# A change to a kernel

A Trainium2 kernel in raw Bass. Each change is traced through the code before it is run; then its result is given, and at the end why.

## The inputs

From the reference program:

~~~python
kernel_name = 'mk_seq_postln_d1_jaxref_r4_5e6651'
_drawn_inputs = setup_inputs
def setup_inputs(seed: int=0):
    np.random.seed(seed)
    _w = jnp.asarray
    def _L0_attn_setup():
        import math
        import jax, jax.numpy as jnp
        import numpy as np
        B, S, DIM, HEADS = (1, 512, 256, 16)
        HEAD_DIM = DIM // HEADS
        key = jax.random.key(seed)
        ks = jax.random.split(key, 6)
        scale = DIM ** (-0.5)
        x = jax.random.normal(ks[0], (B, S, DIM), jnp.float32)
        wq = jax.random.normal(ks[1], (DIM, DIM), jnp.float32) * scale
        wk = jax.random.normal(ks[2], (DIM, DIM), jnp.float32) * scale
        wv = jax.random.normal(ks[3], (DIM, DIM), jnp.float32) * scale
        wo = jax.random.normal(ks[4], (DIM, DIM), jnp.float32) * scale
        pope_bias = -jax.random.uniform(ks[5], (HEADS, HEAD_DIM), jnp.float32) * 3.0
        return {'x': x, 'wq': wq, 'wk': wk, 'wv': wv, 'wo': wo, 'pope_bias': pope_bias}
    _L0_attn_in = _L0_attn_setup()
    def _L0_ffn_setup():
        import math
        import jax, jax.numpy as jnp
        import numpy as np
        D_MODEL = 256
        D_HIDDEN = 1024
        N_EXPERTS = 8
        TOP_K = 2
        CAPACITY_FACTOR = 1.25
        key = jax.random.key(seed)
        ks = jax.random.split(key, 8)
        s = 0.02
        x = jax.random.normal(ks[0], (4, 512, D_MODEL), dtype=jnp.float32)
        router_w = jax.random.normal(ks[1], (D_MODEL, N_EXPERTS), dtype=jnp.float32) * s
        router_b = jnp.zeros((N_EXPERTS,), dtype=jnp.float32)
        w1 = jax.random.normal(ks[2], (N_EXPERTS, D_MODEL, D_HIDDEN), dtype=jnp.float32) * s
        b1 = jnp.zeros((N_EXPERTS, D_HIDDEN), dtype=jnp.float32)
        w2 = jax.random.normal(ks[3], (N_EXPERTS, D_HIDDEN, D_MODEL), dtype=jnp.float32) * s
        b2 = jnp.zeros((N_EXPERTS, D_MODEL), dtype=jnp.float32)
        return {'x': x, 'router_w': router_w, 'router_b': router_b, 'w1': w1, 'b1': b1, 'w2': w2, 'b2': b2}
    _L0_ffn_in = _L0_ffn_setup()
    _d = {'L0_attn_x': _L0_attn_in['x'], 'L0_attn_wq': _L0_attn_in['wq'], 'L0_attn_wk': _L0_attn_in['wk'], 'L0_attn_wv': _L0_attn_in['wv'], 'L0_attn_wo': _L0_attn_in['wo'], 'L0_attn_pope_bias': _L0_attn_in['pope_bias'], 'L0_ffn_router_w': _L0_ffn_in['router_w'], 'L0_ffn_router_b': _L0_ffn_in['router_b'], 'L0_ffn_w1': _L0_ffn_in['w1'], 'L0_ffn_b1': _L0_ffn_in['b1'], 'L0_ffn_w2': _L0_ffn_in['w2'], 'L0_ffn_b2': _L0_ffn_in['b2']}
    _x0 = _d['L0_attn_x']
    _d['L0_attn_x'] = jax.random.normal(jax.random.fold_in(jax.random.key(seed), 1), (4, 1024, 256), dtype=_x0.dtype)
    del _x0
    return _d
def setup_inputs(seed=0):
    import zlib
    import numpy as np
    out = dict(_drawn_inputs(seed))
    spreads = {'L0_ffn_router_b': (0.0, 0.473), 'L0_ffn_b1': (0.0, 0.8), 'L0_ffn_b2': (0.0, 0.4)}
    factors = {}
    for name, (base, spread) in spreads.items():
        noise = np.random.default_rng([zlib.crc32(name.encode()), seed]).standard_normal(out[name].shape)
        drawn = base * np.exp(spread * noise) if base else spread * noise
        out[name] = jnp.asarray(drawn.astype(out[name].dtype))
    for name, factor in factors.items():
        out[name] = (out[name] * factor).astype(out[name].dtype)
    return out
~~~

## The kernel

This version passes the check below. Parts that the changes do not touch are left out, as marked.

~~~python
from contextlib import ExitStack
import concourse.bass as bass
from concourse import mybir
F32 = mybir.dt.float32
F32R = mybir.dt.float32r
BF16 = mybir.dt.bfloat16
I32 = mybir.dt.int32
ALU = mybir.AluOpType
ACT = mybir.ActivationFunctionType
AX = mybir.AxisListType
P = 128
BATCH, SEQ, DIM, HEADS = 4, 1024, 256, 16
HD = DIM // HEADS
EXPERTS, HIDDEN = 8, 1024
TOKENS = BATCH * SEQ
CAP = -(-TOKENS * 5 // (EXPERTS * 4))
SLOTS = EXPERTS * CAP
# ... lines 18 to 20 left out
TB = SEQ // P
GH = 4
GROUPS = HEADS // GH
HALF = SEQ // 2
STEPS = 2 * TB
NG = BATCH * GROUPS
# ... lines 27 to 29 left out
BOUND = 60.0
ST = CAP // P
HK = HIDDEN // P
CH = CAP // 2
GATES = DIM
# ... lines 35 to 40 stand in the diff
        at.setdefault(s, []).append(job)
    for i in range(4):
        put(-10 + i, ("qk", 0, i))
        put((1, 5, 9, 13)[i], ("qk", 1, i))
    for i in range(TB):
# ... lines 46 to 51 left out
    for b in range(BATCH - 1):
# ... lines 53 to 61 left out
    for u, (b, t0, t1) in enumerate(UNITS):
        s0, t = STEPS * GROUPS * (b + 1), TAIL[u]
        for n, s in enumerate(t.get("tile", ())):
            put(s0 + s, ("tile", u, t0 + n))
        put(s0 + t["place"], ("place", u))
    return at
def softplus_steps(at):
    hosts = {4: 5, 5: 9, 6: 13, 7: 17}
    for b in range(BATCH - 1):
        s0 = STEPS * GROUPS * b
        for i in range(4):
            hosts[8 * b + 8 + i] = s0 + (30, 38, 46, 49)[i]
            hosts[8 * b + 12 + i] = s0 + (62, 70, 75, 79)[i]
    return hosts
UNITS = [(b, 0, TB) for b in range(BATCH - 1)] + [(BATCH - 1, 0, TB // 2), (BATCH - 1, TB // 2, TB)]
ORDER = [(blk // 2, blk % 2) for blk in range(2 * NG - 4)] + [(NG - 2, 0), (NG - 1, 0), (NG - 2, 1), (NG - 1, 1)]
# ... lines 78 to 84 stand in the diff
    jobs = misc_schedule()
    soft_at = softplus_steps(jobs)
    first, last = min(jobs), NSTEP + TAIL[-1]["place"] + 1
    number, n = {}, 0
    for s in range(first, last + 1):
# ... lines 90 to 92 left out
    split_d = nc.dram_tensor("split_scratch", (2, BATCH, 2, HEADS, 2 * HD, SEQ), F32).ap()
    disp_d = nc.dram_tensor("dispatched", (SLOTS, WIDE), F32).ap()
    sum_d = nc.dram_tensor("sum_scratch", (TOKENS + CAP, DIM), F32).ap()
    with ExitStack() as both:
        sb2 = lambda name, shape, dt=F32: both.enter_context(nc.sbuf_tensor(name, shape, dt))
        ident = sb2("ident", [P, P])
        area_k = sb2("area_k", [P, KC * 2 * SEQ])
# ... lines 100 to 109 stand in the diff
    raw2 = area_k[:, KC * HIDDEN:].rearrange("p (k n) -> p k n", k=HK)
    w1s = area_s[:].rearrange("p (s k n) -> p s k n", s=2, k=KC)
    w2s = area_q[:].rearrange("p s a n -> p s (a n)").rearrange("p s (k n) -> p s k n", k=HK)
# ... lines 113 to 123 stand in the diff
        wqks = [sb(f"wqk_{n}", [P, 2, KC, DIM], F32R) for n in ("hi", "lo")]
        wvs = [sb(f"wv_{n}", [P, KC, TOKEN], F32R) for n in ("hi", "lo")]
        woT = sb("woT", [P, KC, TOKEN])
        woz = sb("woz", [P, TOKEN])
        wr = sb("wr", [P, KC, EXPERTS])
# ... lines 129 to 134 left out
        slot_base = sb("slot_base", [P, TB, EXPERTS])
        token_no = sb("token_no", [P, BATCH * TB])
# ... lines 137 to 144 left out
        pairs = sb("pairs", [1, P])
        flags = sb("flags", [1, NG // 2], I32)
# ... lines 147 to 151 left out
        NPB, NSB = 4, 3
        prob = [sb(f"prob{i}", [P, 2 * HALF]) for i in range(NPB)]
        oraw = sb("oraw", [P, HALF])
        oden = sb("oden", [P, HALF])
# ... lines 156 to 162 stand in the diff
        wv = spare[:, TB * WIDE - KC * TOKEN:].rearrange("p (k n) -> p k n", k=KC)
        xT = ress[0][:].rearrange("p t d -> p (t d)")[:, 0:KC * SEQ].rearrange("p (k n) -> p k n", k=KC)
        stats = sb("stats", [P, TB, 6])
        mv = sb("mv", [P, TB, 2])
        lnt = sb("lnt", [P, 5, 2, TB])
        again = sb("again", [P, BATCH, TB])
        staged = sb("staged", [P, KC * HALF])
        plain = [staged[:, 2 * DIM * i:2 * DIM * (i + 1)].rearrange("p (t d) -> p t d", t=2) for i in range(2)]
        wqk = staged[:].rearrange("p (q k n) -> p q k n", q=2, k=KC)
        x_half = staged[:].rearrange("p (k n) -> p k n", k=KC)
        xlog = sb("xlog", [P, 2, TB, EXPERTS])
        rt = sb("rt", [P, 12, TB, EXPERTS])
# ... lines 175 to 181 stand in the diff
        spsum = [ctx.enter_context(nc.psum_tensor(f"spsum{i}", [P, 2, HALF], F32)) for i in range(NSB)]
        opsum = ctx.enter_context(nc.psum_tensor("opsum", [P, HALF], F32))
        misc = ctx.enter_context(nc.psum_tensor("misc", [P, HALF], F32))
        s_bias, s_krow = sem("s_bias"), sem("s_krow")
# ... lines 186 to 200 left out
        s_full, s_free = sem("s_misc_full"), sem("s_misc_free")
# ... lines 202 to 214 left out
        s_logit, s_gexp, s_mask, s_idx = sem("s_logit"), sem("s_gexp"), sem("s_mask"), sem("s_idx")
        s_scat, s_x1d, s_x1l = sem("s_scat"), sem("s_x1d"), sem("s_x1d_last")
# ... lines 217 to 221 left out
        GEN = 2 * GH * TB
        NCONST = 8
        SPLIT_X = (14, 22)
        block = ctx.enter_context(nc.Block(no_gpsimd_drain=True))
        early = sum(len(jobs.get(s, ())) for s in range(first, 0))
        late = sum(len(jobs.get(s, ())) for s in range(first, NSTEP + 1))
        banks = [misc, *(b[:, n, :] for b in spsum for n in range(2))]
        def bank(job):
            n = number[job]
            if n < early:
                kind, _, i = (*job, 0)[:3]
# ... lines 233 to 236 left out
        def last_bank(t):
            n = t - TB // 2
            return spsum[(2, 0)[n // 2]][:, n % 2, :]
# ... lines 240 to 260 left out
        for u, (_, t0, t1) in enumerate(UNITS):
            rows_ready.append(rows_ready[-1] + ((t1 - t0) // 2 if "pairs" in TAIL[u] else 1))
        def pairs_at(s):
            return [(u, i) for u, (b, t0, t1) in enumerate(UNITS) for i in range((t1 - t0) // 2)
                    if "pairs" in TAIL[u] and s == STEPS * GROUPS * (b + 1) + TAIL[u]["pairs"][i]]
        def tail_at(s, what):
            for u, (b, _, _) in enumerate(UNITS):
# ... lines 268 to 290 left out
        def store(eng, c, i):
# ... lines 292 to 295 left out
            for part in range(2):
                eng.dma_start(split_d[qk, b, part, 8 * ct:8 * ct + 8, :, HALF * half:HALF * (half + 1)]
# ... lines 298 to 300 left out
        def write_x1(eng, u, done):
            b, t0, t1 = UNITS[u]
            eng.wait_ge(s_x1, rows_ready[u + 1])
            eng.dma_start(sum_d[b * SEQ + P * t0:b * SEQ + P * t1].rearrange("(t p) d -> p t d", p=P),
                          ress[b % 2][:, t0:t1, 0:DIM]).then_inc(done, 16)
        @block.sync
        def _(sp):
# ... lines 308 to 318 left out
            sp.dma_start(ident[:], ident_d).then_inc(s_const, 16)
# ... lines 320 to 323 left out
            sp.dma_start(token_no[:], number_d).then_inc(s_const, 16)
            sp.dma_start(slot_base[:].rearrange("p t e -> p (t e)"), base_d).then_inc(s_const, 16)
# ... lines 326 to 387 left out
            for grp in range(NG):
# ... lines 389 to 395 left out
                if grp % GROUPS == 0 and b < BATCH - 1:
# ... lines 397 to 401 left out
                if grp == NG - 2:
                    stored_plain(sp, BATCH - 1)
                    sp.dma_start(x_half, xT_d[BATCH - 1][:, :, HALF:]).then_inc(s_xlast, 16)
                if grp == 1:
                    sp.dma_start(ress[0][:, :, 0:DIM], x_d[0]).then_inc(s_res, 16)
                if grp % GROUPS == 1 and b:
# ... lines 408 to 411 left out
                    if b >= 2:
                        sp.wait_ge(s_scat, 16 * 2 * TB * (b - 1))
                        sp.wait_ge(s_x1d, 16 * (b - 1))
                    sp.dma_start(ress[b % 2][:, :, 0:DIM], x_d[b]).then_inc(s_res, 16)
                if grp == NG - 1:
                    sp.wait_ge(s_hi, NG * 2)
                    sp.dma_start(raw1, w1_d[0].rearrange("(k p) n -> p k n", p=P)).then_inc(s_w0, 16)
                    sp.dma_start(raw2, w2_d[0].rearrange("(k p) n -> p k n", p=P)).then_inc(s_w0, 16)
                gather_heads(2 * grp)
                if grp % GROUPS == 0 and b < BATCH - 1:
                    sp.wait_ge(s_xparts, 2 * b + 1)
                    sp.dma_start(x_half, xT_d[b + 1][:, :, HALF:]).then_inc(s_xhalf, 16)
            for u in range(len(UNITS)):
                if UNITS[u][0] == BATCH - 1:
                    write_x1(sp, u, s_x1l)
            sp.wait_ge(s_plain, 1)
            sp.dma_start(out[BATCH - 1].rearrange("(t p) d -> p t d", p=P), last_plain).then_inc(s_base_last, 16)
            sp.wait_ge(s_x1l, 16 * (len(UNITS) - BATCH + 1))
            sp.wait_ge(s_base_last, 16)
        @block.gpsimd
        def _(pool):
# ... lines 433 to 437 left out
            def late_key_angles(t):
                cols, factor = slice(HALF, SEQ), (ang[:, 3, 0:1], ang[:, 5, 0:1])[t]
                part = rt[:].rearrange("p j t e -> p (j t e)")[:, 0:HALF]
                pool.tensor_scalar(ktrig[:, 0, t, cols], qtrig[:, 1 - t, cols], factor, None, ALU.mult)
                pool.tensor_scalar(part, qtrig[:, t, cols], ang[:, 4, 0:1], None, ALU.mult).then_inc(s_kpart, 1)
                pool.wait_ge(s_kpart, t + 1)
                pool.tensor_tensor(ktrig[:, 0, t, cols], part, ktrig[:, 0, t, cols], ALU.add
# ... lines 445 to 453 left out
            def fill_second(i):
                qk, cols = i % 2, slice(HALF * (i // 2), HALF * (i // 2 + 1))
# ... lines 456 to 459 left out
            def clear_slots():
                pool.wait_ge(s_blank, 16)
                pool.dma_start(disp_d.rearrange("(t p) d -> p t d", p=P),
                               blank.unsqueeze(1).to_broadcast((P, SLOTS // P, WIDE))
                               ).then_inc(s_zero, 16)
                pool.dma_start(sum_d[TOKENS:].rearrange("(t p) d -> p t d", p=P),
                               blank[:, 0:DIM].unsqueeze(1).to_broadcast((P, ST, DIM))
                               ).then_inc(s_zero, 16)
            def split_rest(c, i):
# ... lines 469 to 472 left out
                pool.tensor_tensor(square[:, i], raw[:], raw[:], ALU.mult).then_inc(s_square, 1)
# ... lines 474 to 489 left out
            def split_x(b, half):
                n, cols = 2 * (b - 1) + half, slice(HALF * half, HALF * (half + 1))
# ... lines 492 to 501 left out
            def save(u):
                if UNITS[u][0] < BATCH - 1:
                    write_x1(pool, u, s_x1d)
                pool.wait_ge(s_x1, rows_ready[u + 1])
                pool.wait_ge(s_idx, 2 * u + (2 if UNITS[u][0] < BATCH - 1 else 1))
                pool.wait_ge(s_zero, 32)
            def scatter_rows(u, t, k):
                pool.indirect_dma_start(
                    disp_d, bass.IndirectOffsetOnAxis(ap=scatter_idx[:, k, t:t + 1], axis=0),
                    ress[UNITS[u][0] % 2][:, t, :], None, bounds_check=SLOTS - 1,
                    oob_is_err=False).then_inc(s_scat, 16)
            def scatters_at(u, t):
# ... lines 514 to 520 stand in the diff
                pool.wait_ge(s_x1, rows_ready[u] + i + 1)
                pool.wait_ge(s_again, b + 1)
                pool.wait_ge(s_xparts, 2 * min(b + 2, BATCH - 1))
                if n >= 2:
                    pool.wait_ge(s_base[n % 2], 16 * (n // 2))
                for t in range(2):
                    ins = pool.tensor_scalar(plain[n % 2][:, t, :], ress[b % 2][:, 2 * i + t, 0:DIM],
                                             again[:, b, 2 * i + t:2 * i + t + 1], None, ALU.mult)
                ins.then_inc(s_scaled_pair, 1)
                pool.wait_ge(s_scaled_pair, n + 1)
# ... lines 531 to 541 stand in the diff
                pool.wait_ge(s_sums, 2 * blk + 2)
                pool.tensor_tensor(onorm[:], oraw[:], oden[:], ALU.mult).then_inc(s_norm, 1)
            pool.wait_ge(s_direct[3], 64)
            for i in range(4):
                fill_second(i)
            for s in range(last + 1):
# ... lines 548 to 557 left out
                if s % (STEPS * GROUPS) in SPLIT_X and s < STEPS * GROUPS * (BATCH - 1):
                    split_x(s // (STEPS * GROUPS) + 1, SPLIT_X.index(s % (STEPS * GROUPS)))
                for u, i in pairs_at(s - 1):
                    if UNITS[u][0] < BATCH - 1:
                        plain_pair(u, i)
                for u, (b, t0, t1) in enumerate(UNITS):
                    t = s - (STEPS * GROUPS * (b + 1) + TAIL[u]["place"])
                    if t == 0:
                        save(u)
                    if b == BATCH - 1 and t == 0:
                        scatter(u, range(t0, t1))
# ... lines 569 to 575 stand in the diff
        @block.scalar
        def _(act):
            done = [0]
            def chained(ins):
                done[0] += 1
                ins.then_inc(s_actchain, 1)
                act.wait_ge(s_actchain, done[0])
# ... lines 583 to 597 left out
            def first_values(i):
# ... lines 599 to 601 left out
                act.copy(xlog[:, 0, i], src[:, DIM:TOKEN])
# ... lines 603 to 616 left out
            def rstd_guess(u):
                _, t0, t1 = UNITS[u]
# ... lines 619 to 628 left out
            def gates_exp(u):
                _, t0, t1 = UNITS[u]
                act.wait_ge(s_logit, u + 1)
                act.activation(rt[:, 0, t0:t1], rt[:, 1, t0:t1], ACT.Exp).then_inc(s_gexp, 1)
            first_batch()
            for s in range(last + 1):
                if s < NSTEP:
                    for u in (2 * s, 2 * s + 1):
# ... lines 637 to 639 left out
                        act.activation(prob[u % NPB][:], spsum[u % NSB][:].rearrange("p a n -> p (a n)"),
# ... lines 641 to 645 left out
                if (u := tail_at(s, "rstd")) is not None:
                    rstd_guess(u)
                if (u := tail_at(s, "exp")) is not None:
                    gates_exp(u)
            u = len(UNITS) - 1
            rstd_guess(u)
            act.wait_ge(s_scaled, 1)
            for t in range(TB // 2, TB):
                ins = act.activation(ress[(BATCH - 1) % 2][:, t, 0:DIM], last_bank(t)[:, 0:DIM], ACT.Identity,
# ... lines 655 to 657 left out
            act.wait_ge(s_again, BATCH)
            act.wait_ge(s_x1, rows_ready[-1])
            act.wait_ge(s_full, number["tile", BATCH - 2, TB - 1] + 1)
            for t in range(TB):
                ins = act.mul(last_plain[:, t, :], ress[(BATCH - 1) % 2][:, t, 0:DIM], again[:, BATCH - 1, t:t + 1])
            ins.then_inc(s_plain, 1)
        @block.tensor
        def _(pe):
            def begin(job):
                n, kind, i = number[job], job[0], job[-1]
                if n >= late:
                    pe.wait_ge(s_free, max(n - len(banks) + 1, late))
                elif n >= early:
                    pe.wait_ge(s_free, n)
                elif kind == "v" and i in (5, 6):
                    pe.wait_ge(s_vcopy, i - 4)
                elif kind == "v" and i >= 3:
                    pe.wait_ge(s_free, min(i - 2, 3))
                elif kind in ("norms", "count"):
                    pe.wait_ge(s_free, 3 if kind == "norms" else 4)
# ... lines 678 to 683 left out
            def run(job):
# ... lines 685 to 687 left out
                if kind == "qk":
# ... lines 689 to 691 left out
                    for k in range(KC if c >= KC else 0):
                        for n, (a, b) in enumerate(TERMS):
# ... lines 694 to 728 left out
                elif kind == "tile":
                    b = UNITS[c][0]
                    pe.wait_ge(s_aT, 16 * GH * (2 * GROUPS * (b + 1) if b < BATCH - 1 else 2 * NG - 2))
# ... lines 732 to 734 left out
                elif kind == "place":
                    pe.wait_ge(s_mask, c + 1)
                    _, t0, t1 = UNITS[c]
                    pos = misc[:, 0:(t1 - t0) * EXPERTS].rearrange("p (t e) -> p t e", e=EXPERTS)
# ... lines 739 to 789 left out
            def row_maxima(grp, s0):
                par = grp % 2
                pe.wait_ge(s_free, sum(len(jobs_at(i)) for i in range(first, s0)))
                filled(pe, grp)
                base = (GEN + 2) * grp
                for j in range(GH):
                    rows = slice(ROWS * j, ROWS * (j + 1))
                    for t in range(TB):
                        for half in range(2):
                            m = (j * TB + t) * 2 + half
                            if base + m:
                                pe.wait_ge(g_free, base + m)
# ... lines 802 to 806 left out
                pe.wait_ge(g_free, base + GEN + 1)
                pe.transpose(misc[0:GH * TB, 0:P], gneg[:], ident[:]).then_inc(g_full, 1)
# ... lines 809 to 831 left out
            def values(s):
                (grp, _), kt = ORDER[s // TB], s % TB
                b, h0 = grp // GROUPS, GH * (grp % GROUPS)
                if s % (STEPS * GROUPS) == 0:
                    pe.wait_ge(s_free, number["v", b, TB - 1] + 1)
# ... lines 837 to 898 left out
            pe.wait_ge(s_idx, 2 * len(UNITS))
# ... lines 900 to 905 left out
        def _(dve):
            links = [0]
            def link(ins):
                links[0] += 1
                ins.then_inc(s_chain, 1)
                dve.wait_ge(s_chain, links[0])
            counts = {}
            def tell(ins, s):
                counts[s.name] = counts.get(s.name, 0) + 1
                ins.then_inc(s, 1)
                dve.wait_ge(s, counts[s.name])
# ... lines 917 to 932 left out
            def first_raw(u):
# ... lines 934 to 936 left out
                dve.sem_inc(s_free, 1)
# ... lines 938 to 951 left out
            def centre():
                dve.wait_ge(s_mean, 1)
                tell(dve.scalar_tensor_tensor(wv[:, :, DIM:], banks[6][:, 0:EXPERTS].unsqueeze(1).to_broadcast(
                    (P, KC, EXPERTS)), -1.0 / DIM, wr[:], ALU.mult, ALU.add), s_centred)
            def first_batch():
                dve.wait_ge(s_trig[0], 16)
                key_angles(0, slice(0, HALF))
# ... lines 959 to 972 left out
                dve.sem_inc(s_free, TB)
                counts[s_free.name] += TB
# ... lines 975 to 979 left out
            def split_unit(c, i):
# ... lines 981 to 983 left out
                tell(dve.scalar_tensor_tensor(raw[:], raw[:], 0.0, soft[:], ALU.max, ALU.add), s_raw)
                encode(c, i)
            def encode(c, i):
# ... lines 987 to 992 left out
                link(dve.tensor_tensor(emb[:], raw[:].unsqueeze(1).to_broadcast((P, 2, HALF)),
                                       table[:, :, HALF * half:HALF * (half + 1)], ALU.mult))
            def round_high(u):
# ... lines 996 to 998 left out
                tell(dve.tensor_copy(split[u % 2][:, 0], embs[u % 2][:]), s_hi)
            def read_out(job):
                kind, c, i = (*job, 0)[:3]
                misc = bank(job)
                if kind == "place":
                    gates(c)
                dve.wait_ge(s_full, number[job] + 1)
                if kind == "qk":
# ... lines 1007 to 1010 left out
                    tell(dve.tensor_copy(raw[:], misc[:]), s_free)
                    tell(dve.scalar_tensor_tensor(soft[:], raw[:], -1.0, raw[:], ALU.mult, ALU.min), s_abs)
                elif kind == "v":
                    link(dve.tensor_copy(xlog[:, c % 2, i], misc[:, DIM:TOKEN]))
                    tell(dve.tensor_copy(val[c % 2][:, i, :, 0:HD],
                                         misc[:, 0:DIM].rearrange("p (h d) -> p h d", h=HEADS)), s_free)
                elif kind == "norms":
                    tell(dve.tensor_reduce(tops[:], misc[:], AX.X, ALU.max), s_top)
                    tell(dve.memset(pairs[:], 0.0), s_free)
                elif kind == "count":
                    tell(dve.tensor_copy(pairs[:], misc[0:1, 0:P]), s_free)
                    top, row = pairs[:, 0:P // 2], pairs[:, P // 2:]
                    link(dve.tensor_tensor(top, top, row, ALU.max))
                    link(dve.tensor_tensor(row[:, 0:P // 4], top[:, 0:P // 4], top[:, P // 4:], ALU.mult))
                    link(dve.tensor_reduce(row[:, P // 4:P // 4 + 1], row[:, 0:P // 4], AX.X, ALU.max))
                    tell(dve.tensor_scalar(flags[0:1, c:c + 1], row[:, P // 4:P // 4 + 1],
                                           BOUND ** 2 * HD, None, ALU.is_gt), s_flag)
                elif kind == "fold":
                    link(dve.tensor_copy(woz[:, DIM:], misc[:, KC * EXPERTS:(KC + 1) * EXPERTS]))
                    tell(dve.tensor_copy(woT[:, :, DIM:], misc[:, 0:KC * EXPERTS].rearrange(
                        "p (k e) -> p k e", k=KC)), s_free)
                elif kind == "tile":
                    b, t0, t1 = UNITS[c]
                    res = ress[b % 2]
                    if i == t0:
                        dve.wait_ge(s_res, 16 * (b + 1))
                    link(dve.tensor_tensor(rt[:, 2, i], misc[:, DIM:TOKEN], xlog[:, b % 2, i], ALU.add))
                    tell(dve.tensor_tensor(res[:, i, 0:DIM], misc[:, 0:DIM], res[:, i, 0:DIM], ALU.add), s_free)
                    link(dve.bn_stats(stats[:, i, :], res[:, i, 0:DIM]))
                    link(dve.bn_aggr(mv[:, i, :], stats[:, i, :]))
                    if i + 1 == t1:
                        tell_variances(slice(t0, t1))
                elif kind == "place":
                    _, t0, t1 = UNITS[c]
                    slots(c, misc[:, 0:(t1 - t0) * EXPERTS].rearrange("p (t e) -> p t e", e=EXPERTS))
            def tell_variances(T):
                link(dve.tensor_scalar(lnt[:, 0, 1, T], mv[:, T, 1], 1 + EPS, EPS * EPS, ALU.mult, ALU.add))
                tell(dve.tensor_scalar(lnt[:, 0, 0, T], mv[:, T, 1], EPS, None, ALU.add), s_var)
            def second_scale(b):
                link(dve.tensor_tensor(again[:, b], lnt[:, 4, 1], lnt[:, 0, 0], ALU.mult))
                tell(dve.tensor_tensor(again[:, b], again[:, b], lnt[:, 4, 0], ALU.mult), s_again)
            def wide(a, n):
                return a.unsqueeze(2).to_broadcast((P, n, EXPERTS))
            def logits(t0, t1):
                T, n = slice(t0, t1), t1 - t0
                link(dve.tensor_tensor(rt[:, 0, T], rt[:, 2, T], wide(lnt[:, 4, 0, T], n), ALU.mult))
                link(dve.tensor_tensor(rt[:, 0, T], rt[:, 0, T],
                                       br[:].unsqueeze(1).to_broadcast((P, n, EXPERTS)), ALU.add))
                link(dve.tensor_reduce(rs[:, 0, T], rt[:, 0, T], AX.X, ALU.max))
                tell(dve.tensor_tensor(rt[:, 1, T], rt[:, 0, T], wide(rs[:, 0, T], n), ALU.subtract),
                     s_logit)
            def last_outputs():
# ... lines 1063 to 1067 left out
                for half in range(2):
                    cols = slice(HALF // 2 * half, HALF // 2 * (half + 1))
                    link(dve.reciprocal(oden[:, cols], oden[:, cols]))
                    tell(dve.tensor_tensor(onorm[:, cols], opsum[:, cols], oden[:, cols], ALU.mult), s_norm)
            def last_unit():
# ... lines 1073 to 1085 stand in the diff
                     s_scaled)
                logits(t0, t1)
                top_two(u)
            def norm(u):
                b, t0, t1 = UNITS[u]
                link(dve.tensor_copy(ress[b % 2][:, t0:t1, TOKEN],
                                     token_no[:, TB * UNITS[u][0] + t0:TB * UNITS[u][0] + t1]))
# ... lines 1093 to 1095 left out
                if b < BATCH - 1:
                    second_scale(b)
            def norm_pair(u, i):
                t0, res = UNITS[u][1] + 2 * i, ress[UNITS[u][0] % 2]
                for t in (t0, t0 + 1):
                    ins = dve.tensor_scalar(res[:, t, 0:DIM], res[:, t, 0:DIM], mv[:, t, 0:1],
                                            lnt[:, 4, 0, t:t + 1], ALU.subtract, ALU.mult)
                    if t == t0:
                        link(ins)
                tell(ins, s_x1)
            def top_two(u):
                b, t0, t1 = UNITS[u]
                T, n = slice(t0, t1), t1 - t0
                below = rt[:, 1, T]
                for k in range(2):
                    pick = rt[:, 4 + k, T]
                    if k == 0:
                        link(dve.scalar_tensor_tensor(rt[:, 7, T], below, 0.0, rev[:, T], ALU.is_equal, ALU.mult))
                    else:
                        link(dve.tensor_reduce(rs[:, 4, T], rt[:, 3, T], AX.X, ALU.max))
                        link(dve.tensor_tensor(rt[:, 7, T], rt[:, 3, T], wide(rs[:, 4, T], n), ALU.is_equal))
                        link(dve.tensor_tensor(rt[:, 7, T], rt[:, 7, T], rev[:, T], ALU.mult))
                    link(dve.tensor_reduce(rs[:, 5, T], rt[:, 7, T], AX.X, ALU.max))
                    link(dve.tensor_tensor(pick, rt[:, 7, T], wide(rs[:, 5, T], n), ALU.is_equal))
                    if k == 0:
                        link(dve.scalar_tensor_tensor(rt[:, 3, T], pick, -1e30, below, ALU.mult, ALU.add))
                tell(dve.tensor_tensor(mask[:, T], rt[:, 4, T], rt[:, 5, T], ALU.add), s_mask)
            def gates(u):
                b, t0, t1 = UNITS[u]
                T, n = slice(t0, t1), t1 - t0
                dve.wait_ge(s_gexp, u + 1)
                link(dve.tensor_reduce(rs[:, 1, T], rt[:, 0, T], AX.X, ALU.add))
# ... lines 1128 to 1145 stand in the diff
                                               AX.X, ALU.add))
                        link(dve.tensor_tensor(before[:], before[:], rs[:, 6, 0:EXPERTS], ALU.add))
            def read_outputs(blk):
                dve.wait_ge(s_pv, TB * (blk + 1))
                if blk:
                    dve.wait_ge(s_norm, blk)
                tell(dve.tensor_copy(oraw[:], opsum[:]), s_ofree)
            def sums(part):
# ... lines 1154 to 1157 left out
                tell(dve.reciprocal(half, half), s_sums)
            def general_maxima(grp):
                dve.wait_ge(s_flag, grp // 2 + 1)
                flag = dve.value_load(flags[0:1, grp // 2:grp // 2 + 1], min_val=0, max_val=P)
                with dve.If(flag > 0):
                    full, free = (GEN + 1) * grp, (GEN + 2) * grp
                    for m in range(GEN):
                        dve.wait_ge(g_full, full + m + 1)
                        dve.tensor_reduce(gmax[:, m:m + 1], misc[:], AX.X, ALU.max).then_inc(g_free, 1)
                    dve.wait_ge(g_free, free + GEN)
                    dve.tensor_reduce(gneg[:], gmax[:].rearrange("p (m h) -> p m h", h=2), AX.X, ALU.max,
# ... lines 1169 to 1175 left out
            for s in range(last + 1):
# ... lines 1177 to 1192 left out
                if s == 3:
                    key_angles(1, slice(0, SEQ))
# ... lines 1195 to 1197 left out
                if (u := tail_at(s, "norm")) is not None:
                    norm(u)
                for u, i in pairs_at(s):
                    norm_pair(u, i)
                if (u := tail_at(s, "top")) is not None:
                    top_two(u)
            second_scale(BATCH - 1)
def idle_products(pe, bank, square, count):
    for _ in range(count):
        pe.matmul(bank, square[:], square[:], start=True, stop=True)
def newton(dve, link, lnt):
    link(dve.tensor_tensor(lnt[:, 3], lnt[:, 2], lnt[:, 2], ALU.mult))
# ... lines 1210 to 1219 stand in the diff
        b1 = sb("b1", [P, EXPERTS, HK])
        b2 = sb("b2", [P, EXPERTS, DIM])
        tile_no = sb("tile_no", [P, ST])
        both_rows = sb("rows", [P, 2 * ST * WIDE])
        rows = [both_rows[:, ST * WIDE * i:ST * WIDE * (i + 1)].rearrange("p (t d) -> p t d", t=ST)
# ... lines 1225 to 1227 left out
        add_idx = [sb(f"add_idx{i}", [P, ST], I32) for i in range(3)]
        xe = [sb(f"xe{i}", [P, 2, KC, CAP], F32R) for i in range(2)]
        NH = 3
        hraw = [sb(f"hraw{i}", [P, CAP]) for i in range(NH)]
        hid = sb("hid", [P, 2 * HK * CAP], F32R)
# ... lines 1233 to 1240 left out
        hp = [ctx.enter_context(nc.psum_tensor(f"hp{i}", [P, 2, HALF], F32)) for i in range(2)]
        yp = [ctx.enter_context(nc.psum_tensor(f"yp{i}", [P, HALF], F32)) for i in range(2)]
        tp = [ctx.enter_context(nc.psum_tensor(f"tp{i}", [P, HALF], F32)) for i in range(2)]
# ... lines 1244 to 1256 left out
        block = ctx.enter_context(nc.Block())
# ... lines 1258 to 1260 left out
        def _(sp):
            def load_rows(e):
                if e >= 2:
                    sp.wait_ge(s_index, e - 1)
                sp.dma_start(rows[e % 2], disp_d[e * CAP:(e + 1) * CAP].rearrange("(t p) d -> p t d", p=P)
                             ).then_inc(s_rows[e % 2], 16)
            def load_weights(e):
# ... lines 1268 to 1270 left out
                    sp.wait_ge(s_first_lo, KC)
                sp.dma_start(raw1, w1_d[e].rearrange("(k p) n -> p k n", p=P)).then_inc(s_w1, 16)
                if e >= 2:
                    sp.wait_ge(s_w2lo, KC * (e - 1))
# ... lines 1275 to 1284 stand in the diff
                         ).then_inc(s_bias, 16)
            for e in range(2, EXPERTS):
                load_rows(e)
                load_weights(e)
        @block.gpsimd
        def _(pool):
            def gather_sums(e, t):
                pool.indirect_dma_start(
                    others[:, t, :], None, sum_d,
                    bass.IndirectOffsetOnAxis(ap=add_idx[e % 3][:, t:t + 1], axis=0),
                    bounds_check=TOKENS + CAP - 1).then_inc(s_gather[t], 16)
            def store_sums(e, t):
                pool.wait_ge(s_z, ST * e + t + 1)
                pool.indirect_dma_start(
                    sum_d, bass.IndirectOffsetOnAxis(ap=add_idx[e % 3][:, t:t + 1], axis=0),
                    eo[e % 2][:, t, :], None, bounds_check=TOKENS + CAP - 1).then_inc(s_sum, 16)
            def store_outputs(e, t):
                pool.wait_ge(s_final, ST * e + t + 1)
                if t == 0 and e:
                    pool.wait_ge(s_out, 16 * ST * e)
# ... lines 1305 to 1310 stand in the diff
                if e >= 2:
                    pool.wait_ge(s_h, HK * e + 2)
                    store_outputs(e - 2, 3)
                pool.wait_ge(s_index, e + 1)
# ... lines 1315 to 1334 left out
        def _(pe):
            def turn(e, t):
# ... lines 1337 to 1343 left out
                for k in range(KC):
                    ins = pe.transpose(turned_bank(n)[:, P * k:P * (k + 1)],
                                       rows[e % 2][:, t, P * k:P * (k + 1)], ident[:])
# ... lines 1347 to 1366 left out
            idle_products(pe, yp[1][:, 0:P], ident, 8)
            for t in range(ST):
                turn(0, t)
            for e in range(EXPERTS):
# ... lines 1371 to 1374 left out
                for m in range(HK):
# ... lines 1376 to 1378 left out
                    for h in range(2):
                        if m == 0:
                            pe.wait_ge(s_turned, ST * e + -(-CH * (h + 1) // P))
                        for k in range(KC):
                            for i, (a, b) in enumerate(TERMS):
# ... lines 1384 to 1407 left out
        def _(act):
# ... lines 1409 to 1474 left out
        def _(dve):
            links = [0]
            def link(ins):
                links[0] += 1
                ins.then_inc(s_chain, 1)
                dve.wait_ge(s_chain, links[0])
# ... lines 1481 to 1501 left out
            def index(e):
# ... lines 1503 to 1508 left out
                token = rows[e % 2][:, :, TOKEN]
# ... lines 1510 to 1512 left out
                link(dve.scalar_tensor_tensor(extra[:], token, float(TOKENS), tile_no[:],
                                              ALU.is_ge, ALU.mult))
                dve.tensor_tensor(add_idx[e % 3][:], extra[:], token, ALU.add).then_inc(s_index, 1)
# ... lines 1516 to 1519 left out
            def tell_variances(n, e, T):
                dve.tensor_scalar(lnt[e % 2][:, 0, T], mv[e % 2][:, T, 1], EPS, None, ALU.add).then_inc(s_var, 1)
                dve.wait_ge(s_var, n + 1)
            def scale_and_shift(n, e, T):
                dve.wait_ge(s_rstd, n + 1)
                newton(dve, link, lnt[e % 2][:, :, T])
                dve.scalar_tensor_tensor(lnt[e % 2][:, 5, T], mv[e % 2][:, T, 0], -1.0, lnt[e % 2][:, 4, T],
                                         ALU.mult, ALU.mult).then_inc(s_shift, 1)
            def prepare(e, t):
# ... lines 1529 to 1532 left out
                link(dve.scalar_tensor_tensor(others[:, t, :], b2[:, e, :], g, others[:, t, :], ALU.mult, ALU.add))
            def add_own(e, t):
# ... lines 1535 to 1538 left out
                link(dve.scalar_tensor_tensor(others[:, t, :], yp[n % 2][:, DIM:2 * DIM], g, others[:, t, :],
                                              ALU.mult, ALU.add))
                dve.scalar_tensor_tensor(eo[e % 2][:, t, :], yp[n % 2][:, 0:DIM], g, others[:, t, :],
                                         ALU.mult, ALU.add).then_inc(s_z, 1)
                dve.wait_ge(s_z, n + 1)
            def first_remainders(raw_w, parts_w):
                rows = raw_w.shape[1] // KC
                for part in (slice(rows * k, rows * (k + 1)) for k in range(KC)):
# ... lines 1547 to 1552 left out
            for e in range(EXPERTS):
# ... lines 1554 to 1564 left out
                if e:
                    tell_variances(e - 1, e - 1, slice(0, ST))
                for t in range(ST):
# ... lines 1568 to 1570 left out
                    if e and t == 0:
                        scale_and_shift(e - 1, e - 1, slice(0, ST))
                    if e == LAST and t:
                        scale_and_shift(LAST + t - 1, e, slice(t - 1, t))
# ... lines 1575 to 1580 left out
                    if e == LAST:
                        variance(e, t)
                        tell_variances(LAST + t, e, slice(t, t + 1))
            scale_and_shift(LAST + ST - 1, LAST, slice(ST - 1, ST))
def kernel(L0_attn_x, L0_attn_wq, L0_attn_wk, L0_attn_wv, L0_attn_wo, L0_attn_pope_bias,
           L0_ffn_router_w, L0_ffn_router_b, L0_ffn_w1, L0_ffn_b1, L0_ffn_w2, L0_ffn_b2):
    import numpy as np
    import concourse.bacc as bacc
    from concourse.bass_utils import run_bass_kernel_spmd
    def parts(a):
        a = np.asarray(a)
        return np.ascontiguousarray(a.reshape(-1, P, a.shape[1]).transpose(1, 0, 2))
    x = np.asarray(L0_attn_x)
    pos = np.arange(SEQ, dtype=np.float32)
    inv = (10000.0 ** -(np.arange(HD) / HD)).astype(np.float32)
    angle = (pos[None, :] * inv[:, None]).astype(np.float32).astype(np.float64)
    trig = np.stack([np.cos(angle), np.sin(angle)], axis=1).astype(np.float32)
    e = np.arange(EXPERTS, dtype=np.float32)
    last = np.zeros((GH, ROWS, DIM), np.float32)
    last[:, :HD] = np.asarray(L0_attn_wo).T[-GH * HD:].reshape(GH, HD, DIM)
    last = last.reshape(P, DIM)
    arrays = {
        "x": np.ascontiguousarray(x.reshape(BATCH, TB, P, DIM).transpose(0, 2, 1, 3)),
        "xT": np.ascontiguousarray(x.reshape(BATCH, SEQ, KC, P).transpose(0, 3, 2, 1)),
        "wq": parts(np.asarray(L0_attn_wq).T),
        "wk": parts(np.asarray(L0_attn_wk).T),
        "wv": parts(np.asarray(L0_attn_wv).T),
        "wo": parts(np.asarray(L0_attn_wo).T),
        "bias": np.ascontiguousarray(np.asarray(L0_attn_pope_bias).reshape(KC, P).T),
        "wr": parts(L0_ffn_router_w),
        "br": np.asarray(L0_ffn_router_b).reshape(1, EXPERTS),
        "w1": np.ascontiguousarray(L0_ffn_w1),
        "b1": np.ascontiguousarray(np.asarray(L0_ffn_b1).reshape(EXPERTS, HK, P).transpose(2, 0, 1)),
        "w2": np.ascontiguousarray(L0_ffn_w2),
        "b2": np.ascontiguousarray(np.asarray(L0_ffn_b2).reshape(1, EXPERTS * DIM)),
        "trig": np.ascontiguousarray(np.tile(trig, (P // HD, 1, 1))),
        "ident": np.eye(P, dtype=np.float32),
# ... lines 1618 to 1624 stand in the diff
        "woz": last,
        "tile": np.tile(P * np.arange(ST, dtype=np.float32), (P, 1)),
    }
    nc = bacc.Bacc("TRN2", target_bir_lowering=False, num_devices=1)
    args = [nc.dram_tensor(f"in_{n}", a.shape, mybir.dt.from_np(a.dtype), kind="ExternalInput").ap()
            for n, a in arrays.items()]
    out = nc.dram_tensor("out", (BATCH, SEQ, DIM), F32, kind="ExternalOutput").ap()
# ... lines 1632 to 1634 left out
~~~

## The check

Each version is built for the chip and then run in the instruction-level simulator with its race detector on. The run must end, and the outputs must be finite and agree with the reference within bounds. A version can fail by a data race, a semaphore race, a deadlock, NaN or inf, wrong values, a read of memory that it has not written, or a refusal by the build. The simulator fills memory that was never written with NaN and refuses most reads of bytes that still belong to an earlier tile.

## Change 1, to the kernel above

~~~diff
--- before.py
+++ after.py
@@ -35,6 +35,7 @@
 TOKEN = DIM + EXPERTS
 WIDE = TOKEN + 1
 OOB = 2 * SLOTS
+UNCHOSEN = 4 * SLOTS
 def misc_schedule():
     at = {}
     def put(s, job):
@@ -78,7 +79,7 @@
 LOOP = dict(tile=(10, 11, 12, 13, 15, 18, 19, 21), rstd=22, norm=24, exp=27, pairs=(25, 26, 29, 33), top=28,
             place=34)
 TAIL = [LOOP] * (BATCH - 1) + [
-    dict(tile=(-10, -9, -7, -6), rstd=-4, norm=-4, pairs=(-4, -3), exp=-3, top=-3, place=0),
+    dict(tile=(-10, -9, -7, -6), rstd=-5, norm=-4, pairs=(-3, -2), exp=-3, top=-4, place=-1),
     dict(place=1)]
 def build(nc, x_d, xT_d, wq_d, wk_d, wv_d, wo_d, bias_d, wr_d, br_d, w1_d, b1_d, w2_d, b2_d,
           trig_d, ident_d, tri_d, blocks_d, rev_d, base_d, blank_d, number_d, wop_d, woz_d, tile_d, out):
@@ -100,10 +101,14 @@
         area_q = sb2("area_q", [P, 2, 2, SEQ], F32R)
         area_s = sb2("area_s", [P, 2 * 2 * 2 * HALF], F32R)
         areas = (area_k, area_q, area_s)
+        last_rows = sb2("last_rows", [P, TB, WIDE])
+        scatter_idx = sb2("scatter_idx", [P, 2, TB], I32)
+        s_lower, s_upper = (both.enter_context(nc.semaphore(n)) for n in ("s_lower_rows", "s_upper_rows"))
+        late_rows = (last_rows, scatter_idx, s_lower, s_upper)
         attention(nc, jobs, soft_at, number, first, last, x_d, xT_d, wq_d, wk_d, wv_d, wo_d, bias_d, wr_d,
                   br_d, trig_d, ident_d, tri_d, blocks_d, rev_d, base_d, blank_d, number_d, wop_d, woz_d, w1_d,
-                  w2_d, split_d, disp_d, sum_d, ident, areas, out)
-        experts(nc, w1_d, b1_d, w2_d, b2_d, tile_d, disp_d, sum_d, ident, areas, out)
+                  w2_d, split_d, disp_d, sum_d, ident, areas, late_rows, out)
+        experts(nc, w1_d, b1_d, w2_d, b2_d, tile_d, disp_d, sum_d, ident, areas, late_rows, out)
 def weight_views(areas):
     area_k, area_q, area_s = areas
     raw1 = area_k[:, 0:KC * HIDDEN].rearrange("p (k n) -> p k n", k=KC)
@@ -113,11 +118,12 @@
     return raw1, raw2, w1s, w2s
 def attention(nc, jobs, soft_at, number, first, last, x_d, xT_d, wq_d, wk_d, wv_d, wo_d, bias_d, wr_d, br_d,
               trig_d, ident_d, tri_d, blocks_d, rev_d, base_d, blank_d, number_d, wop_d, woz_d, w1_d, w2_d,
-              split_d, disp_d, sum_d, ident, areas, out):
+              split_d, disp_d, sum_d, ident, areas, late_rows, out):
     with ExitStack() as ctx:
         sb = lambda name, shape, dt=F32: ctx.enter_context(nc.sbuf_tensor(name, shape, dt))
         sem = lambda name: ctx.enter_context(nc.semaphore(name))
         area_k, area_q, area_s = areas
+        last_rows, scatter_idx, s_lower, s_upper = late_rows
         qtrig = sb("qtrig", [P, 2, SEQ])[:]
         ktrig = area_k[:].rearrange("p (k t n) -> p k t n", k=KC, t=2)
         raw1, raw2, w1s, w2s = weight_views(areas)
@@ -156,7 +162,7 @@
         tri_f, blocks_f = oraw[:, 0:P], oraw[:, P:2 * P]
         onorm = sb("onorm", [P, HALF])
         aTs = [sb(f"aT{i}", [P, KC, SEQ]) for i in range(2)]
-        ress = [sb(f"res{i}", [P, TB, WIDE]) for i in range(2)]
+        ress = [sb("res0", [P, TB, WIDE]), last_rows]
         spare = ress[1][:].rearrange("p t d -> p (t d)")
         wop = spare[:, 0:KC * (DIM + P)].rearrange("p (k n) -> p k n", k=KC)
         blank = spare[:, KC * (DIM + P):KC * (DIM + P) + WIDE]
@@ -175,7 +181,6 @@
         rs = sb("rs", [P, 16, TB])
         mask = sb("mask", [P, TB, EXPERTS], BF16)
         before = sb("before", [P, EXPERTS], BF16)
-        scatter_idx = sb("scatter_idx", [P, 2, TB], I32)
         gmax = sb("gmax", [P, 2 * GH * TB])
         gneg = sb("gneg", [P, GH * TB])
         grow = sb("grow", [GH * TB, P], F32R)
@@ -514,7 +519,7 @@
                 b, t0, t1 = UNITS[u]
                 if b == BATCH - 1:
                     return ()
-                pace = 16 if b < BATCH - 2 else 15
+                pace = 16 if b < BATCH - 2 else 13
                 return [n for n in range(2 * t0, 2 * t1) if t == 2 + pace * n // TB]
             def plain_pair(u, i):
                 b, n = UNITS[u][0], TB // 2 * UNITS[u][0] + i
@@ -531,11 +536,11 @@
                 pool.dma_start(out[b, 2 * P * i:2 * P * (i + 1)].rearrange("(t p) d -> p t d", p=P),
                                plain[n % 2]).then_inc(s_base[n % 2], 16)
             def scatter(u, tiles):
-                for k in range(2):
-                    if k:
-                        pool.wait_ge(s_idx, 2 * u + 2)
-                    for t in tiles:
-                        scatter_rows(u, t, k)
+                for t in tiles:
+                    lower_or_upper_row(pool, late_rows, disp_d, t, 0)
+                pool.wait_ge(s_idx, 2 * u + 2)
+                for t in tiles if u < len(UNITS) - 1 else ():
+                    lower_or_upper_row(pool, late_rows, disp_d, t, 1)
             def normalise(blk):
                 if blk:
                     pool.wait_ge(s_aT, 16 * GH * blk)
@@ -569,7 +574,7 @@
                     for n in scatters_at(u, t):
                         pool.wait_ge(s_score, 2 * s)
                         scatter_rows(u, n // 2, n % 2)
-            pool.wait_ge(s_scat, 16 * 2 * TB * BATCH)
+            pool.wait_ge(s_scat, 16 * 2 * TB * (BATCH - 1))
             pool.wait_ge(s_x1d, 16 * (BATCH - 1))
             for i in range(2):
                 pool.wait_ge(s_base[i], 16 * TB // 4 * (BATCH - 1))
@@ -1073,13 +1078,15 @@
                 u = len(UNITS) - 1
                 b, t0, t1 = UNITS[u]
                 T = slice(t0, t1)
-                link(dve.tensor_copy(ress[b % 2][:, T, TOKEN], token_no[:, TB * b + t0:TB * b + t1]))
                 for t in range(t0, t1):
                     dve.wait_ge(s_last, t - t0 + 1)
                     link(dve.bn_stats(stats[:, t, :], last_bank(t)[:, 0:DIM]))
                     link(dve.bn_aggr(mv[:, t, :], stats[:, t, :]))
-                    link(dve.tensor_tensor(rt[:, 2, t], last_bank(t)[:, DIM:TOKEN], xlog[:, b % 2, t], ALU.add))
                 tell_variances(T)
+                for n, pair in enumerate((spsum[2], spsum[0])):
+                    two = slice(t0 + 2 * n, t0 + 2 * n + 2)
+                    link(dve.tensor_tensor(rt[:, 2, two], pair[:, :, DIM:TOKEN], xlog[:, b % 2, two], ALU.add))
+                link(dve.tensor_copy(ress[b % 2][:, T, TOKEN], token_no[:, TB * b + t0:TB * b + t1]))
                 dve.wait_ge(s_rstd, u + 1)
                 newton(dve, link, lnt[:, :, :, T])
                 tell(dve.scalar_tensor_tensor(rs[:, 7, T], mv[:, T, 0], -1.0, lnt[:, 4, 0, T], ALU.mult, ALU.mult),
@@ -1128,18 +1135,20 @@
                 link(dve.reciprocal(rs[:, 2, T], rs[:, 1, T]))
                 link(dve.tensor_tensor(ress[b % 2][:, T, GATES:GATES + EXPERTS], rt[:, 0, T], wide(rs[:, 2, T], n),
                                        ALU.mult))
+                link(dve.scalar_tensor_tensor(rt[:, 10, T], mask[:, T], -float(UNCHOSEN), slot_base[:, T],
+                                              ALU.mult, ALU.add))
             def slots(u, pos):
                 b, t0, t1 = UNITS[u]
                 T, n = slice(t0, t1), t1 - t0
                 link(dve.tensor_scalar(rt[:, 8, T], pos, float(CAP), float(OOB), ALU.is_gt, ALU.mult))
-                tell(dve.tensor_tensor(rt[:, 9, T], pos, slot_base[:, T], ALU.add), s_free)
+                tell(dve.tensor_tensor(rt[:, 9, T], pos, rt[:, 10, T], ALU.add), s_free)
                 link(dve.tensor_tensor(rt[:, 9, T], rt[:, 9, T], rt[:, 8, T], ALU.add))
                 if t0 == 0 and b:
                     dve.wait_ge(s_scat, 16 * 2 * TB * b)
-                for k in range(2):
-                    link(dve.tensor_tensor(rt[:, 10 + k, T], rt[:, 4 + k, T], rt[:, 9, T], ALU.mult))
-                    with nc.allow_low_precision(reason="whole numbers below 2 ** 24: exact"):
-                        tell(dve.tensor_reduce(scatter_idx[:, k, T], rt[:, 10 + k, T], AX.X, ALU.add), s_idx)
+                with nc.allow_low_precision(reason="whole numbers below 2 ** 24: exact"):
+                    tell(dve.tensor_reduce(scatter_idx[:, 0, T], rt[:, 9, T], AX.X, ALU.min), s_idx)
+                    link(dve.tensor_tensor(rt[:, 11, T], rt[:, 9, T], mask[:, T], ALU.mult))
+                    tell(dve.tensor_reduce(scatter_idx[:, 1, T], rt[:, 11, T], AX.X, ALU.max), s_idx)
                 if u < len(UNITS) - 1:
                     with nc.allow_low_precision(reason="counts of tiles, below 256: exact"):
                         link(dve.tensor_reduce(rs[:, 6, 0:EXPERTS], mask[:, T].rearrange("p t e -> p e t"),
@@ -1210,10 +1219,16 @@
     link(dve.tensor_tensor(lnt[:, 3], lnt[:, 3], lnt[:, 0], ALU.mult))
     link(dve.tensor_scalar(lnt[:, 3], lnt[:, 3], -0.5, 1.5, ALU.mult, ALU.add))
     link(dve.tensor_tensor(lnt[:, 4], lnt[:, 2], lnt[:, 3], ALU.mult))
-def experts(nc, w1_d, b1_d, w2_d, b2_d, tile_d, disp_d, sum_d, ident, areas, out):
+def lower_or_upper_row(pool, late_rows, disp_d, t, k):
+    last_rows, scatter_idx, *done = late_rows
+    pool.indirect_dma_start(
+        disp_d, bass.IndirectOffsetOnAxis(ap=scatter_idx[:, k, t:t + 1], axis=0),
+        last_rows[:, t, :], None, bounds_check=SLOTS - 1, oob_is_err=False).then_inc(done[k], 16)
+def experts(nc, w1_d, b1_d, w2_d, b2_d, tile_d, disp_d, sum_d, ident, areas, late_rows, out):
     with ExitStack() as ctx:
         sb = lambda name, shape, dt=F32: ctx.enter_context(nc.sbuf_tensor(name, shape, dt))
         sem = lambda name: ctx.enter_context(nc.semaphore(name))
+        _, _, s_lower, s_upper = late_rows
         raw1, raw2, w1s_0, w2s_0 = weight_views(areas)
         w1s = [w1s_0, sb("w1s", [P, 2, KC, HIDDEN], F32R)[:]]
         w2s = [w2s_0, sb("w2s", [P, 2, HK, DIM], F32R)[:]]
@@ -1275,10 +1290,12 @@
                 else:
                     sp.wait_ge(s_first_lo, 2 * KC)
                 sp.dma_start(raw2, w2_d[e].rearrange("(k p) n -> p k n", p=P)).then_inc(s_w2, 16)
+            sp.wait_ge(s_lower, 16 * TB)
             for t in range(ST):
                 sp.dma_start(rows[0][:, t], disp_d[P * t:P * (t + 1)]).then_inc(s_first[t], 16)
             sp.dma_start(b1[:], b1_d).then_inc(s_b1, 16)
             sp.dma_start(tile_no[:], tile_d).then_inc(s_tile, 16)
+            sp.wait_ge(s_upper, 16 * TB)
             load_rows(1)
             load_weights(1)
             sp.dma_start(b2[:].rearrange("p e d -> p (e d)"), b2_d.to_broadcast((P, EXPERTS * DIM))
@@ -1305,6 +1322,8 @@
                 pool.indirect_dma_start(
                     rows_out, bass.IndirectOffsetOnAxis(ap=add_idx[e % 3][:, t:t + 1], axis=0),
                     eo[e % 2][:, t, :], None, bounds_check=TOKENS - 1, oob_is_err=False).then_inc(s_out, 16)
+            for t in range(TB // 2, TB):
+                lower_or_upper_row(pool, late_rows, disp_d, t, 1)
             for e in range(EXPERTS):
                 if e:
                     store_sums(e - 1, ST - 1)
@@ -1618,7 +1637,7 @@
         "tri": np.triu(np.ones((P, P), np.float32)),
         "blocks": np.kron(np.eye(P // HD, dtype=np.float32), np.ones((HD, HD), np.float32)),
         "rev": np.tile(EXPERTS - e, (P, TB)).astype(np.float32),
-        "base": np.tile(e * CAP - 1, (P, TB)).astype(np.float32),
+        "base": np.tile(e * CAP - 1 + UNCHOSEN, (P, TB)).astype(np.float32),
         "blank": np.pad(TOKENS + np.arange(P, dtype=np.float32)[:, None], ((0, 0), (TOKEN, 0))),
         "number": np.arange(TOKENS, dtype=np.float32).reshape(BATCH * TB, P).T.copy(),
         "wop": np.concatenate([parts(np.asarray(L0_attn_wo)), parts(last.T)], axis=2),
~~~

### Trace

1. Hunks in order.
 - `UNCHOSEN = 4 * SLOTS`.
 - `TAIL[3]`: rstd -5, pairs (-3,-2), top -4, place -1.
 - `last_rows`, `scatter_idx`, `s_lower` and `s_upper` go to the outer stack and are passed to both phases. `ress[1]` becomes `last_rows`.
 - Scatter pace 15 becomes 13.
 - `scatter` uses the new semaphores, and the final `s_scat` wait drops to three batches.
 - `last_unit`: logit adds are paired and moved; the token copy moves.
 - `gates` writes `rt[:, 10]`; `slots` uses min and max.
 - `experts`: two SP waits, and four Pool scatters at the start.
 - `base` gains UNCHOSEN.

2. Index arithmetic. CAP = 640, SLOTS = 5120, OOB = 10240, UNCHOSEN = 20480. `rt[:, 10] = mask * -20480 + (640e - 1 + 20480)`, so a chosen expert holds 640e - 1 and an unchosen one 20479 + 640e. Adding `pos` gives a chosen slot below 5120 when pos <= 640. A chosen overflow reaches at most 10240 + 4479 + 4096 = 18815, below the smallest unchosen value 20479. The minimum is therefore always a chosen entry. Every value is below 2**24 and exact.

3. Does min/max still cover both choices? `rt[:, 11] = rt[:, 9] * mask` is zero for unchosen experts, and two experts are chosen. Min and max are then the two chosen entries. If only the lower expert overflows, min is the higher expert's slot and max is at least 10240, dropped by `bounds_check=SLOTS - 1, oob_is_err=False`. No row is lost or doubled. A valid expert-0 slot (0 to 639) is always the minimum, since any other valid slot is at least 640 and an overflow at least 10240.

4. Who writes the operands first? `mask` is written and told in `top_two(u)`. `gates(u)` runs in `read_out` of the place job on the same VectorE queue, after `top_two(u)`. `rt[:, 10, T]` is linked, and `slots` follows it at once. The old code wrote `rt[:, 10]` and `rt[:, 11]` as scratch, and `rt` has 12 planes. Operands are SBUF except `pos`, the only PSUM input of its two instructions. The int32 reductions stand under `allow_low_precision`. Legal.

5. Tail times. STEPS = 16, GROUPS = 4, and 32 blocks of 8 steps give NSTEP = 256. Unit 3: last tile at 250, rstd 251, norm 252, top 252, pairs 253 and 254, exp 253, place 255. The tile-to-rstd gap of one step is LOOP's (21, 22). In the VectorE loop `norm` comes before `top_two` in one step. Lines 1093-1095 of `norm` are left out; `logits` has to precede the exp at 253, which waits `s_logit`, and no other printed call serves the loop units. Top at 252 rests on that call being inside `norm`.

6. Can place at 255 deadlock? PE waits `s_mask` 4, from VectorE step 252. VectorE `gates` waits `s_gexp` 4, from ScalarE step 253, where `gates_exp` itself waits only `s_logit`. `slots` then waits `s_scat >= 16*2*8*3 = 768`. Unit 2 places at 192 + 34 = 226; the last scatter n = 15 is at t = 2 + 13*15//8 = 26, step 252, behind `s_score` 504. With the old pace it was 2 + 28 = 30, step 256, which would have been after the new place on Pool: `scatter` at 255 would wait for `s_idx` while VectorE waited for step 256's DMA. Pace 13 closes that cycle.

7. Job counts. `late` counts jobs with s <= 256, so moving unit 3's place from 256 to 255 leaves it unchanged. Unit 4's place at 257 stays number `late`, and its wait `max(n - 6, late)` is `late`, met once unit 3's `slots` tells `s_free`. Consistent.

8. Pool scatter at 255. `save(3)` waits the two pair counts through `s_x1`, `s_idx` 7 (2*3 + 1) and `s_zero` 32. Units 0 to 2 gave 6; the min gives 7 and the max 8. Tiles 0 to 3 lower are issued, then 8 is awaited before upper. Unit 4 waits 9, issues tiles 4 to 7 lower, waits 10, and issues no upper. PE's `s_idx` wait of `2 * len(UNITS)` = 10 still holds.

9. Semaphore totals. `s_lower` gets 8 DMAs of 16 = 128 = `16 * TB`. `s_upper` gets 4 in attention and 4 in `experts`, 128 again. Each is waited once, at its full total, so no partial count can satisfy the wait. `s_scat` now counts only batches 0 to 2: 3 * 256 = 768, matching the lowered end wait.

10. Do in-flight scatters outlive their source? `last_rows` and `scatter_idx` sit on `both`, and nothing printed in `experts` writes either. The deferred upper scatters of tiles 4 to 7 start after the attention block. Before them, Pool itself waited the last unit's `s_x1` in `save(4)` and `s_idx` 10 in `scatter`; gates and token columns are linked ahead of `s_idx`. The sources are complete.

11. Expert 0 reads `disp_d[0:640]` after `s_lower` 128, while upper scatters may still run on another queue. The Trainium skill's DMA page says nothing but a completion semaphore orders two DMAs. Do the bytes overlap? By step 3 upper scatters hit only slots 640 and up, or are dropped. Batches 0 to 2 were awaited by Pool, the clearing by `s_zero`. Expert 1 waits `s_upper` before `load_rows(1)`, and SP issues later rows after it. The accesses are disjoint. A detector that takes an indirect destination as all of `disp_d` would object; how it treats one is not shown.

12. Does SP's `s_upper` wait close a cycle? Pool issues the four upper scatters at the top of its `experts` stream, before any wait on expert work. SP can always proceed.

13. `last_unit`. `last_bank` gives tiles 4, 5 in `spsum[2]` and 6, 7 in `spsum[0]`, in index order. `pair[:, :, DIM:TOKEN]` is [P, 2, 8], as are `rt[:, 2, two]` and `xlog[:, b % 2, two]`. All four `s_last` waits precede. ScalarE reads these banks only after `s_scaled`, told after the linked adds, so no bank is read by both at once. `logits` follows the adds. The token copy is before `s_idx`.

14. Space. `experts` gains 8 * 265 * 4 = 8480 bytes plus 64. Printed buffers come to about 175 KiB; lines 1225-1227 and 1233-1240 are left out, so no exact total forms. With two `eo` and one `others` at 5 KiB each it is near 190 of about 208 KiB.

15. Index reuse: unit 3's `s_scat` 768 wait covers all of batch 2's reads of `scatter_idx`, so unit 4 may write its columns. Unit 3's own DMAs read columns 0 to 3 only.

16. No fault follows from the printed lines. The riskiest access is the read of expert 0's slots beside unfinished upper scatters; `sp.wait_ge(s_lower, 16 * TB)` together with the min closes it by address. What remains is conservative treatment of indirect writes, and hidden space. The forecast is a pass.

Verdict before the run: it passes the check (chance of passing: 81 in 100).

### Result

The version passed the check.

## Why change 1 passed

A near version deadlocked:

~~~text
DeadlockException: Deadlock detected!
simulate(): machine quiescent with 25 timeline(s) still parked — deadlock:
  core 0 I-1476: parked on SemWait { wait: SyncWait { sync_type: semaphore, id: 179, ant_name: Some("s_idx"), wait_mode: sem_ge_imm, wait_value: Some(7), wait_reg: None }, receive_overhead_ns: 8 }
  core 0 I-24260: parked on SemWait { wait: SyncWait { sync_type: semaphore, id: 180, ant_name: Some("s_scat"), wait_mode: sem_ge_imm, wait_value: Some(768), wait_reg: None }, receive_overhead_ns: 7 }
[cut]
~~~

From that version to this one:

~~~diff
--- before.py
+++ after.py
@@ -520,5 +520,5 @@
                 if b == BATCH - 1:
                     return ()
-                pace = 16 if b < BATCH - 2 else 15
+                pace = 16 if b < BATCH - 2 else 13
                 return [n for n in range(2 * t0, 2 * t1) if t == 2 + pace * n // TB]
             def plain_pair(u, i):
~~~

The place most easily broken is the earlier `place=-1` of unit 3, at step 255, against the last scatters of batch 2. `slots` for unit 3 has `t0 == 0` and `b` = 3, so VectorE runs `dve.wait_ge(s_scat, 16 * 2 * TB * b)`, which is 768, before it writes `scatter_idx` and tells `s_idx`. Pool runs `save(3)` at step 255 and waits there for `s_idx` 7.

Batch 2 places at 192 + 34 = 226. With pace 15 its last two scatters, n = 14 and 15, fall at t = 28 and 30 (2 + 210//8 and 2 + 225//8), so n = 14 comes at step 254 and n = 15 at step 256. Pool would reach n = 15 only after `save(3)`. That is the cycle in the near version's message: one instruction parked on `s_idx` 7, another on `s_scat` 768.

`pace = 16 if b < BATCH - 2 else 13` puts n = 15 at t = 2 + 195//8 = 26, step 252, ahead of step 255 on Pool's queue. All 48 scatters are then issued before Pool parks, and 768 is reached. The rule, taken from the code: a queue must issue what another engine awaits before it waits for a signal that this engine gives only behind that wait.

On a chip. No chip run of this version is shown, and a pass in the simulator leaves that open.

The trace in hindsight. The forecast was right. Step 6 decided it: it recounted both paces and named the very cycle that the near version met. Steps 8 and 9 fix the counts on its two sides, `s_idx` 7 and `s_scat` 768.

Step 6 misplaces one wait: with the old pace Pool parks on `s_idx` 7 inside `save(3)`, before it reaches `scatter`, as the message shows. Step 5 rested on the left-out lines of `norm`, step 14 on left-out buffers. The pass settles that space suffices and that the detector accepts the expert 0 read beside upper scatters; step 11's address argument stands on the code, not on the run.

To carry over. When a job that waits for DMA completions is moved earlier, recount the step at which the issuing queue sends the last of them, and check that it precedes that queue's own wait on the job.
